# A change to a kernel

A Trainium2 kernel in Tile for eight cores. Each change is traced through the code before it is run; then its result is given, and at the end why.

## The inputs

From the reference program:

~~~python
kernel_name = 'mk_seq_postln_d1_jaxref_r4_a18bfd'
~~~

The reference program's inputs, by name, type and shape, before any split over the cores:

~~~text
L0_attn_x: bfloat16 [4, 1024, 256]
L0_attn_Wq_down: bfloat16 [256, 1024]
L0_attn_Wk_down: bfloat16 [256, 1024]
L0_attn_Wv_down: bfloat16 [256, 1024]
L0_attn_Wq_up_c: bfloat16 [64, 8]
L0_attn_Wq_up_e: bfloat16 [64, 8]
L0_attn_Wk_up_c: bfloat16 [64, 8]
L0_attn_Wk_up_e: bfloat16 [64, 8]
L0_attn_Wv_up: bfloat16 [64, 16]
L0_attn_Wc: bfloat16 [256, 256]
L0_ffn_router_w: bfloat16 [8, 256]
L0_ffn_router_b: bfloat16 [8]
L0_ffn_temperature: bfloat16 [1]
L0_ffn_wg: bfloat16 [8, 256, 512]
L0_ffn_wp: bfloat16 [8, 256, 512]
L0_ffn_wo: bfloat16 [8, 512, 256]
~~~

## The kernel

This version passes the check below.

~~~python
import math
import ml_dtypes
import numpy as np
import concourse.bass as bass
from concourse import mybir
F32 = mybir.dt.float32
BF16 = mybir.dt.bfloat16
F32R = mybir.dt.float32r
I32 = mybir.dt.int32
AF = mybir.ActivationFunctionType
ALU = mybir.AluOpType
AX = mybir.AxisListType
D_LO = 4.0e-31
D_HI = 1.0e36
def input_shard_spec():
    return {}
def _tables():
    inv = 1.0 / 10000.0 ** (np.arange(0, 8, 2, dtype=np.float32) / np.float32(8.0))
    inv8 = np.concatenate([inv, inv]).astype(np.float32)
    t = np.arange(1024, dtype=np.float32)
    ang = t[:, None] * inv8[None, :]
    sgn = np.where(np.arange(8) % 2 == 0, -1.0, 1.0).astype(np.float32)
    cs = np.concatenate([np.cos(ang), np.sin(ang) * sgn], 1).astype(np.float32)
    ident = np.eye(128, dtype=np.float32)
    kk = np.arange(128)[:, None]
    j = np.arange(128)[None, :]
    kcs = cs.reshape(8, 128, 16).transpose(1, 0, 2).reshape(128, 128)
    shift = np.round(4.0 * np.minimum(50.0, 10.0 + 34.0 * np.log2(t + 1.0) / 5.0))
    par = []
    for p in range(2):
        m = (kk <= 2 * j + p).astype(np.float32)
        own = np.array([[256 * i + 2 * jj + p for i in range(4)] for jj in range(128)])
        par.append(np.concatenate([m, m, m[:, :64], m[:, :64], cs[own].reshape(128, 64), kcs, ident, -shift[own]], 1))
    par = np.stack(par, 0)
    fb = np.concatenate([np.tile(t[None, :], (128, 1)), np.arange(128)[:, None]], 1)
    return ident.astype(ml_dtypes.bfloat16), par.astype(np.float32), fb.astype(np.float32)
def _plain(tc, nc, ins, out_d, fb_d, env):
    wk, ident, identf, kcs, ones = env["wk"], env["ident"], env["identf"], env["kcs"], env["ones"]
    layernorm = env["layernorm"]
    with (
        tc.sbuf_pool(name="fb", bufs=1) as fb,
        tc.psum_pool(name="fbp", bufs=4) as fbp,
    ):
        def ps2(dtype=F32):
            return fbp.tile([128, 1024 if dtype == F32 else 2048], dtype, name="fbps", tag="fbps")
        tab = fb.tile([128, 1025], F32, name="tab")
        nc.sync.dma_start(out=tab[:], in_=fb_d[:, :])
        ST = fb.tile([128, 48], BF16, name="fST")
        pieces = [("k_up_c", 16, 8), ("k_up_e", 24, 8), ("v_up", 32, 16), ("q_up_c", 0, 8), ("q_up_e", 8, 8)]
        for n, c0, w in pieces:
            nc.sync.dma_start(out=ST[:, c0:c0 + w], in_=ins["L0_attn_W" + n][:, :].unsqueeze(0).to_broadcast([2, 64, w]))
        WU = fb.tile([128, 3, 32], F32, name="fWU")
        nc.vector.memset(WU[:], 0.0)
        for n in range(3):
            for hh in range(2):
                sl = slice(64 * hh, 64 * hh + 64)
                nc.vector.tensor_copy(WU[sl, n, 16 * hh:16 * hh + 16], ST[sl, 16 * n:16 * n + 16])
        WCf = fb.tile([128, 2, 256], F32, name="fWC")
        nc.vector.tensor_copy(WCf[:], env["WC"][:])
        RWT = fb.tile([128, 2, 8], F32, name="fRWT")
        pt = ps2(BF16)
        for k in range(2):
            nc.tensor.transpose(pt[:, k * 8:(k + 1) * 8], env["RW"][:, k * 128:(k + 1) * 128], ident[0:8, 0:8])
        nc.vector.tensor_copy(RWT[:], pt[:, 0:16].rearrange("p (k e) -> p k e", k=2))
        X = fb.tile([128, 8, 256], BF16, name="fX")
        XT = fb.tile([128, 2, 1024], BF16, name="fXT")
        V8 = fb.tile([128, 8, 16, 16], F32, name="fV8")
        T4 = [h_[:].bitcast(F32).rearrange("p (g n) -> p g n", g=4) for h_ in env["H"]]
        X1 = fb.tile([128, 8, 256], F32, name="fX1")
        X1T = fb.tile([128, 2, 1024], BF16, name="fX1T")
        S8 = fb.tile([128, 8, 8], F32, name="fS8")
        GM = fb.tile([128, 8, 8], F32, name="fGM")
        MB = fb.tile([128, 1024], F32, name="fMB")
        row = fb.tile([128, 1], F32, name="frow")
        with tc.For_i(0, 4, 1) as b:
            nc.sync.dma_start(out=X[:], in_=ins["L0_attn_x"][bass.ds(b, 1), :, :].rearrange("o (n p) c -> p (o n) c", p=128))
            for k in range(2):
                pt = ps2(BF16)
                for n in range(8):
                    nc.tensor.transpose(pt[:, n * 128:(n + 1) * 128], X[:, n, k * 128:(k + 1) * 128], ident)
                nc.vector.tensor_copy(XT[:, k, :], pt[:, 0:1024])
            QK = fb.tile([128, 2, 8, 16, 16], F32, name="fQK", tag="fA")
            QKV = [QK[:, 0], QK[:, 1], V8[:]]
            for t, nm in enumerate("qkv"):
                wd = fb.tile([128, 2, 1024], BF16, name="fWD", tag="fWD")
                nc.sync.dma_start(out=wd[:], in_=ins["L0_attn_W%s_down" % nm].rearrange("(k p) n -> p k n", p=128))
                for m in range(8):
                    pl = ps2()
                    for hf in range(2):
                        for k in range(2):
                            nc.tensor.matmul(pl[:, hf * 512:(hf + 1) * 512], lhsT=wd[:, k, m * 128:(m + 1) * 128],
                                             rhs=XT[:, k, hf * 512:(hf + 1) * 512], start=k == 0, stop=k == 1)
                    lat = fb.tile([128, 1024], F32, name="flat", tag="big", bufs=2)
                    nc.scalar.copy(lat[:], pl[:])
                    pu = ps2()
                    for n in range(8):
                        nc.tensor.matmul(pu[:, n * 32:(n + 1) * 32], lhsT=lat[:, n * 128:(n + 1) * 128], rhs=WU[:, t, :],
                                         start=True, stop=True)
                    nc.vector.tensor_copy(QKV[t][:, :, 2 * m:2 * m + 2, :], pu[:, 0:256].rearrange("p (n h d) -> p n h d", n=8, h=2))
            for t in range(2):
                for n in range(8):
                    pad = fb.tile([128, 16, 32], F32, name="fpad", tag="fpad", bufs=2)
                    nc.vector.memset(pad[:, :, 16:32], 0.0)
                    src = QKV[t][:, n, :, :]
                    nc.vector.tensor_copy(pad[:, :, 0:8], src[:, :, 0:8])
                    nc.vector.tensor_tensor(pad[:, :, 8:16], src[:, :, 8:16], kcs[:, n, 0:8].unsqueeze(1).to_broadcast([128, 16, 8]), ALU.mult)
                    t2 = fb.tile([128, 16, 8], F32, name="ft2", tag="ft2", bufs=2)
                    e2 = src[:, :, 8:16].rearrange("p h (a two) -> p h a two", two=2)
                    o2 = t2[:].rearrange("p h (a two) -> p h a two", two=2)
                    s2 = kcs[:, n, 8:16].rearrange("p (a two) -> p a two", two=2)
                    for w in range(2):
                        nc.vector.tensor_tensor(o2[:, :, :, w], e2[:, :, :, 1 - w],
                                                s2[:, :, w].unsqueeze(1).to_broadcast([128, 16, 4]), ALU.mult)
                    nc.vector.tensor_tensor(pad[:, :, 8:16], pad[:, :, 8:16], t2[:], ALU.add)
                    pt = ps2()
                    for g in range(4):
                        nc.tensor.transpose(pt[:, g * 128:(g + 1) * 128], pad[:, 4 * g:4 * g + 4, :].rearrange("p h c -> p (h c)"), identf)
                    nc.vector.tensor_copy(T4[t][:, :, n * 128:(n + 1) * 128], pt[:, 0:512].rearrange("p (g n) -> p g n", g=4))
            nc.vector.tensor_copy(row[:], tab[:, 1024:1025])
            with tc.For_i(0, 8, 1) as i:
                QI = fb.tile([128, 4, 128], F32, name="fQI", tag="fQI")
                nc.vector.tensor_copy(QI[:], T4[0][:, :, bass.ds(i * 128, 128)])
                nc.vector.tensor_scalar(MB[:], tab[:, 0:1024], row[:, 0:1], -1e30, ALU.is_gt, ALU.mult)
                nc.vector.tensor_scalar_add(row[:], row[:], 128.0)
                Y = fb.tile([128, 256], F32, name="fY", tag="fY")
                for h in range(16):
                    g, r = h // 4, 32 * (h % 4)
                    pS = ps2()
                    for hf in range(2):
                        nc.tensor.matmul(pS[:, hf * 512:(hf + 1) * 512], lhsT=QI[r:r + 32, g, :],
                                         rhs=T4[1][r:r + 32, g, hf * 512:(hf + 1) * 512], start=True, stop=True)
                    sb = fb.tile([128, 1024], F32, name="fsb", tag="big", bufs=2)
                    nc.vector.scalar_tensor_tensor(sb[:], pS[:], 0.25, MB[:], ALU.mult, ALU.add)
                    mx = fb.tile([128, 4], F32, name="fmx", tag="fmx", bufs=2)
                    nc.vector.tensor_reduce(mx[:, 0:1], sb[:], AX.X, ALU.max)
                    nc.vector.tensor_scalar_mul(mx[:, 1:2], mx[:, 0:1], -1.0)
                    nc.scalar.activation(sb[:], sb[:], AF.Exp, bias=mx[:, 1:2])
                    nc.vector.tensor_reduce(mx[:, 2:3], sb[:], AX.X, ALU.add)
                    nc.vector.reciprocal(mx[:, 3:4], mx[:, 2:3])
                    pT = ps2()
                    for kb in range(8):
                        nc.tensor.transpose(pT[:, kb * 128:(kb + 1) * 128], sb[:, kb * 128:(kb + 1) * 128], identf)
                    PT = fb.tile([128, 1024], F32, name="fPT", tag="fPT")
                    nc.scalar.copy(PT[:], pT[:])
                    py = ps2()
                    for kb in range(8):
                        nc.tensor.matmul(py[:, 0:16], lhsT=PT[:, kb * 128:(kb + 1) * 128], rhs=V8[:, kb, h, :],
                                         start=kb == 0, stop=kb == 7)
                    nc.vector.tensor_scalar_mul(Y[:, h * 16:(h + 1) * 16], py[:, 0:16], mx[:, 3:4])
                def transposed(src, name, dtype=F32):
                    pt = ps2()
                    for k in range(2):
                        nc.tensor.transpose(pt[:, k * 128:(k + 1) * 128], src[:, k * 128:(k + 1) * 128], identf)
                    o = fb.tile([128, 2, 128], F32, name=name, tag=name)
                    nc.vector.tensor_copy(o[:], pt[:, 0:256].rearrange("p (k n) -> p k n", k=2))
                    return o
                YT = transposed(Y, "fYT")
                pw = ps2()
                for k in range(2):
                    nc.tensor.matmul(pw[:, 0:256], lhsT=YT[:, k, :], rhs=WCf[:, k, :], start=k == 0, stop=k == 1)
                pre = fb.tile([128, 256], F32, name="fpre", tag="fpre")
                nc.vector.tensor_copy(pre[:], X[:, bass.ds(i, 1), :].rearrange("p o c -> p (o c)"))
                nc.vector.tensor_tensor(pre[:], pw[:, 0:256], pre[:], ALU.add)
                x1 = fb.tile([128, 256], F32, name="fx1", tag="fx1")
                layernorm([x1[:]], [pre[:]])
                nc.vector.tensor_copy(X1[:, bass.ds(i, 1), :], x1[:].unsqueeze(1))
                xT = transposed(x1, "fxT")
                nc.vector.tensor_copy(X1T[:, :, bass.ds(i * 128, 128)], xT[:])
                pr = ps2()
                for k in range(2):
                    nc.tensor.matmul(pr[:, 0:8], lhsT=xT[:, k, :], rhs=RWT[:, k, :], start=k == 0, stop=k == 1)
                sr = fb.tile([128, 8], F32, name="fsr", tag="fsr")
                nc.vector.tensor_tensor(sr[:], pr[:, 0:8], env["RB"][:, 0:8], ALU.add)
                nc.vector.tensor_scalar_mul(sr[:], sr[:], env["ITEMP"][:, 0:1])
                nc.vector.tensor_copy(S8[:, bass.ds(i, 1), :], sr[:].unsqueeze(1))
            def sm(name, shape):
                return fb.tile([128] + shape, F32, name=name, tag=name)
            bt = lambda a: a.unsqueeze(1).to_broadcast([128, 8, 8])
            be = lambda a: a.unsqueeze(2).to_broadcast([128, 8, 8])
            R, V, T, c1, K, U = sm("fR", [8]), sm("fV", [8]), sm("fTT", [8, 8]), sm("fc1", [8]), sm("fK", [8, 8]), sm("fU", [8, 8])
            nc.vector.tensor_reduce(R[:], S8[:], AX.X, ALU.max)
            nc.vector.tensor_tensor(K[:], S8[:], be(R[:]), ALU.subtract)
            nc.scalar.activation(T[:], K[:], AF.Exp)
            nc.vector.tensor_reduce(R[:], T[:], AX.X, ALU.add)
            nc.vector.reciprocal(R[:], R[:])
            nc.vector.tensor_reduce(V[:], K[:].rearrange("p t e -> p e t"), AX.X, ALU.max)
            pc = ps2()
            nc.tensor.transpose(pc[0:8, 0:128], V[:], identf)
            nc.vector.tensor_reduce(c1[0:8, 0:1], pc[0:8, 0:128], AX.X, ALU.max)
            nc.vector.tensor_scalar_mul(c1[0:8, :], identf[0:8, 0:8], c1[0:8, 0:1])
            pb = ps2()
            nc.tensor.matmul(pb[:, 0:8], lhsT=ones[0:8, :], rhs=c1[0:8, :], start=True, stop=True)
            nc.vector.tensor_copy(V[:], pb[:, 0:8])
            nc.vector.tensor_tensor(K[:], K[:], bt(V[:]), ALU.subtract)
            nc.scalar.activation(K[:], K[:], AF.Exp)
            for it in range(3):
                if it:
                    nc.vector.tensor_tensor(T[:], K[:], bt(V[:]), ALU.mult)
                    nc.vector.tensor_reduce(R[:], T[:], AX.X, ALU.add)
                    nc.vector.reciprocal(R[:], R[:])
                nc.vector.tensor_tensor(U[:], K[:], be(R[:]), ALU.mult)
                pc = ps2()
                nc.tensor.matmul(pc[:, 0:64], lhsT=ones[:], rhs=U[:].rearrange("p t e -> p (t e)"), start=True, stop=True)
                nc.vector.tensor_reduce(V[:], pc[:, 0:64].rearrange("p (t e) -> p e t", t=8), AX.X, ALU.add)
                nc.vector.reciprocal(V[:], V[:])
            nc.vector.tensor_tensor(U[:], U[:], bt(V[:]), ALU.mult)
            top, gs, ts = sm("ftop", [8, 8]), sm("fgs", [8]), sm("fts", [8])
            nc.vector.tensor_reduce(gs[:], U[:], AX.X, ALU.add)
            nc.vector.tensor_scalar_add(gs[:], gs[:], 1e-8)
            nc.vector.reciprocal(gs[:], gs[:])
            nc.vector.tensor_tensor(U[:], U[:], be(gs[:]), ALU.mult)
            for t in range(8):
                nc.vector.max(top[:, t, :], U[:, t, :])
            nc.vector.tensor_tensor(ts[:].unsqueeze(2), top[:, :, 0:1], top[:, :, 1:2], ALU.add)
            nc.vector.tensor_scalar_add(ts[:], ts[:], 1e-8)
            nc.vector.reciprocal(ts[:], ts[:])
            nc.vector.tensor_tensor(GM[:], U[:], top[:, :, 1:2].to_broadcast([128, 8, 8]), ALU.is_ge)
            nc.vector.tensor_tensor(GM[:], GM[:], U[:], ALU.mult)
            nc.vector.tensor_tensor(GM[:], GM[:], be(ts[:]), ALU.mult)
            WO = fb.tile([128, 4, 8, 256], BF16, name="fWO", tag="fA")
            for e in range(8):
                nc.sync.dma_start(out=WO[:, :, e, :], in_=ins["L0_ffn_wo"][e].rearrange("(k p) n -> p k n", p=128))
            with tc.For_i(0, 8, 1) as i:
                xi = fb.tile([128, 2, 128], BF16, name="fxi", tag="fxi")
                nc.vector.tensor_copy(xi[:], X1T[:, :, bass.ds(i * 128, 128)])
                gi = fb.tile([128, 8], F32, name="fgi", tag="fgi")
                nc.vector.tensor_copy(gi[:], GM[:, bass.ds(i, 1), :].rearrange("p o e -> p (o e)"))
                acc = fb.tile([128, 256], F32, name="facc", tag="facc")
                nc.vector.tensor_scalar_mul(acc[:], X1[:, bass.ds(i, 1), :].rearrange("p o c -> p (o c)"), 2.0)
                for e in range(8):
                    pg = ps2()
                    for w, W in enumerate((env["WG"], env["WP"])):
                        for f in range(4):
                            for k in range(2):
                                nc.tensor.matmul(pg[:, w * 512 + f * 128:w * 512 + (f + 1) * 128], lhsT=W[:, k, e, f * 128:(f + 1) * 128],
                                                 rhs=xi[:, k, :], start=k == 0, stop=k == 1)
                    gr = fb.tile([128, 512], BF16, name="fgr", tag="fgr", bufs=2)
                    nc.scalar.activation(gr[:], pg[:, 0:512], AF.Relu)
                    hh = fb.tile([128, 512], BF16, name="fhh", tag="fhh", bufs=2)
                    nc.vector.tensor_tensor(hh[:], pg[:, 512:1024], gr[:], ALU.mult)
                    po = ps2()
                    for f in range(4):
                        nc.tensor.matmul(po[:, 0:256], lhsT=hh[:, f * 128:(f + 1) * 128], rhs=WO[:, f, e, :], start=f == 0, stop=f == 3)
                    nc.vector.scalar_tensor_tensor(acc[:], po[:, 0:256], gi[:, e:e + 1], acc[:], ALU.mult, ALU.add)
                ob = fb.tile([128, 256], BF16, name="fob", tag="fob")
                layernorm([ob[:]], [acc[:]])
                nc.sync.dma_start(out=out_d[bass.ds(b, 1), bass.ds(i * 128, 128), :].rearrange("o n c -> (o n) c"), in_=ob[:])
def kernel(tc, ins, outs):
    nc = tc.nc
    groups = [list(range(8))]
    ident_np, par_np, fb_np = _tables()
    ident_d = nc.inline_tensor(ident_np, name="ident_tab")
    fb_d = nc.inline_tensor(fb_np, name="fb_tab")
    par_d = nc.inline_tensor(par_np, name="par_tab")
    x_d = ins["L0_attn_x"]
    out_d = outs[0]
    pid = nc.partition_id()
    batch = pid // 2
    par = pid % 2
    with (
        tc.sbuf_pool(name="cst", bufs=1) as cst,
        tc.sbuf_pool(name="work", bufs=2) as wk,
    ):
        nc.scalar.preload_act_table_set("natural_log_exp_and_others")
        stc = tc.sbuf_pool(name="stp", bufs=1)
        stp = stc.__enter__()
        pp = [None]
        turn = [0, True]
        def mm(dtype=F32):
            n = 512 if dtype == F32 else 1024
            turn[0] += 1
            if turn[1] and turn[0] % 2:
                return accp.tile([128, n], dtype, name="acc", tag="acc")
            return pp[0].tile([128, n], dtype, name="mm", tag="mm")
        mm_ctx = tc.psum_pool(name="mmp", bufs=2)
        pp[0] = mm_ctx.__enter__()
        sc_ctx = tc.psum_pool(name="sc", bufs=2)
        scp = sc_ctx.__enter__()
        acc_ctx = tc.psum_pool(name="acc", bufs=2)
        accp = acc_ctx.__enter__()
        def big(dtype=F32):
            return scp.tile([128, 1024 if dtype == F32 else 2048], dtype, name="sc", tag="sc")
        warm = cst.tile([128, 512], BF16, name="warm")
        nc.vector.memset(warm[:], 0.0)
        wps = accp.tile([128, 512], F32, name="acc", tag="acc")
        for _ in range(9):
            nc.tensor.matmul(wps[:], lhsT=warm[:, 0:128], rhs=warm[:], start=True, stop=True)
        H = [cst.tile([128, 8192], BF16, name="H%d" % t) for t in range(2)]
        X = H[0][:, 6144:8192].rearrange("p (n c) -> p n c", n=8)
        WD = {n: H[0][:, 2048 * m:2048 * (m + 1)].rearrange("p (k n) -> p k n", k=2) for m, n in enumerate("kvq")}
        KP = H[1][:].rearrange("p (g n) -> p g n", g=8)
        xb = x_d[bass.ds(batch, 1), :, :].rearrange("o (n p) c -> p (o n) c", p=128)
        identt = cst.tile([128, 128], BF16, name="identt")
        wd_src = {n: ins["L0_attn_W%s_down" % n].rearrange("(k p) n -> p k n", p=128) for n in "kvq"}
        ident = identt[:]
        ST = stp.tile([128, 48], BF16, name="ST")
        def st_load(eng, n, c0, w):
            eng.dma_start(out=ST[:, c0:c0 + w], in_=ins["L0_attn_W" + n][:, :].unsqueeze(0).to_broadcast([2, 64, w]))
        nc.scalar.dma_start(out=identt[:], in_=ident_d[:, :])
        nc.sync.dma_start(out=WD["k"], in_=wd_src["k"])
        st_load(nc.scalar, "k_up_c", 16, 8)
        st_load(nc.scalar, "k_up_e", 24, 8)
        st_load(nc.scalar, "v_up", 32, 16)
        nc.sync.dma_start(out=X[:, 0:4, :], in_=xb[:, 0:4, :])
        nc.sync.dma_start(out=WD["v"], in_=wd_src["v"])
        nc.sync.dma_start(out=WD["q"], in_=wd_src["q"])
        st_load(nc.scalar, "q_up_c", 0, 8)
        st_load(nc.scalar, "q_up_e", 8, 8)
        part = cst.tile([128, 708], F32, name="part")
        nc.sync.dma_start(out=part[:], in_=par_d[bass.ds(par, 1), :, :].rearrange("o p n -> (o p) n"))
        maskt = part[:, 0:384]
        qcs = part[:, 384:448].rearrange("p (i c) -> p i c", i=4)
        kcs = part[:, 448:576].rearrange("p (i c) -> p i c", i=8)
        identf = part[:, 576:704]
        nc.sync.dma_start(out=X[:, 4:8, :], in_=xb[:, 4:8, :])
        XQ = cst.tile([128, 4, 256], BF16, name="XQ")
        xq_src = x_d[bass.ds(batch, 1), :, :].rearrange("o (i j two) c -> two j (o i) c", i=4, two=2)
        nc.scalar.dma_start(out=XQ[:], in_=xq_src[bass.ds(par, 1), :, :, :].rearrange("o j i c -> (o j) i c"))
        WC = cst.tile([128, 2, 256], BF16, name="WC")
        nc.gpsimd.dma_start(out=WC[:], in_=ins["L0_attn_Wc"].rearrange("(k p) n -> p k n", p=128))
        RW = cst.tile([8, 256], BF16, name="RW")
        nc.gpsimd.dma_start(out=RW[:], in_=ins["L0_ffn_router_w"][:, :])
        RB = cst.tile([128, 16], BF16, name="RB")
        nc.gpsimd.dma_start(out=RB[:, 0:8], in_=ins["L0_ffn_router_b"][:].unsqueeze(0).to_broadcast([128, 8]))
        nc.gpsimd.dma_start(out=RB[:, 8:9], in_=ins["L0_ffn_temperature"][:].unsqueeze(0).to_broadcast([128, 1]))
        WG = cst.tile([128, 2, 8, 512], BF16, name="WG")
        WP = cst.tile([128, 2, 8, 512], BF16, name="WP")
        for e in range(8):
            nc.sync.dma_start(out=WG[:, :, e, :], in_=ins["L0_ffn_wg"][e].rearrange("(k p) n -> p k n", p=128))
            nc.sync.dma_start(out=WP[:, :, e, :], in_=ins["L0_ffn_wp"][e].rearrange("(k p) n -> p k n", p=128))
        WU = stp.tile([128, 3, 32], BF16, name="WU")
        nc.vector.memset(WU[:], 0.0)
        for n, c0 in ((0, 16), (1, 32), (2, 0)):
            for hh in range(2):
                sl = slice(64 * hh, 64 * hh + 64)
                nc.vector.tensor_copy(WU[sl, n, 16 * hh:16 * hh + 16], ST[sl, c0:c0 + 16])
        NT = 4
        TR = [stp.tile([128, 16, 64], BF16, name="TR%d" % r) for r in range(NT + 4)]
        for r in range(NT):
            nc.vector.memset(TR[r][:, :, 48:64], 0.0)
            nc.vector.memset(TR[r][:, :, 48:49], 1.0)
        for i in range(4):
            nc.vector.memset(TR[NT + i][:, :, 49:64], 0.0)
            nc.vector.tensor_copy(TR[NT + i][:, :, 48:49], part[:, 704 + i:705 + i].unsqueeze(1).to_broadcast([128, 16, 1]))
        VA = stp.tile([128, 8, 16, 64], F32R, name="VA")
        for kb in range(8):
            nc.gpsimd.memset(VA[:, kb, :, :].bitcast(F32), 0.0)
            va = VA[:, kb, :, :].rearrange("p (r a) c -> p r a c", a=2)
            for a in range(2):
                nc.gpsimd.memset(va[:, :, a, 32 * a + 16:32 * a + 17].bitcast(F32), 1.0)
        NP = 4
        Pring = [stp.tile([128, 2, 512], F32R, name="P%d" % r) for r in range(NP)]
        ones = cst.tile([128, 128], F32, name="ones")
        nc.gpsimd.memset(ones[:], 1.0)
        epsb = cst.tile([128, 1], F32, name="epsb")
        nc.gpsimd.memset(epsb[:], 1e-5)
        XT = stp.tile([128, 2, 1024], BF16, name="XT")
        XQT = stp.tile([128, 2, 512], BF16, name="XQT")
        WKV = stp.tile([128, 2, 2, 512], BF16, name="WKV")
        WQ = stp.tile([128, 2, 2, 256], BF16, name="WQ")
        QP = stp.tile([128, 8, 512], BF16, name="QP")
        KL = [(k, l) for k in range(2) for l in range(2)]
        def xt4(dst, src):
            ps = mm(BF16)
            for k in range(2):
                for n in range(4):
                    nc.tensor.transpose(ps[:, (k * 4 + n) * 128:(k * 4 + n + 1) * 128], src[:, n, k * 128:(k + 1) * 128], ident)
            nc.vector.tensor_copy(dst, ps[:].rearrange("p (k n) -> p k n", k=2))
        def fold_t(n):
            wdt = stp.tile([128, 8, 256], BF16, name="WDT" + n, tag="WDT", bufs=2)
            ps = big(BF16)
            for m in range(8):
                for k in range(2):
                    nc.tensor.transpose(ps[:, (m * 2 + k) * 128:(m * 2 + k + 1) * 128],
                                        WD[n][:, k, m * 128:(m + 1) * 128], ident)
            for q in range(2):
                eng = nc.vector.tensor_copy if q == 0 else nc.scalar.copy
                eng(wdt[:, q * 4:(q + 1) * 4, :], ps[:, q * 1024:(q + 1) * 1024].rearrange("p (m c) -> p m c", m=4))
            return wdt
        def fold_m(wdt, u, dst):
            ps = mm()
            for k in range(2):
                for m in range(8):
                    nc.tensor.matmul(ps[:, k * 256 + m * 32:k * 256 + (m + 1) * 32], lhsT=wdt[:, m, k * 128:(k + 1) * 128],
                                     rhs=WU[:, u, :], start=True, stop=True)
            p3 = ps[:].rearrange("p (k c) -> p k c", k=2)
            nc.scalar.copy(dst[:, :, 0, :], p3)
            nc.vector.tensor_tensor(dst[:, :, 1, :], p3, dst[:, :, 0, :], ALU.subtract)
        tr = [0, 0]
        def project(isq, i):
            ps = mm() if isq or i >= 4 else big()[:, 0:512]
            if isq:
                for n, (k, l) in enumerate(KL):
                    nc.tensor.matmul(ps[:, 0:256], lhsT=XQT[:, k, i * 128:(i + 1) * 128], rhs=WQ[:, k, l, :], start=n == 0, stop=n == 3)
                cs, dst = qcs[:, i, :], QP[:, :, i * 128:(i + 1) * 128]
            else:
                for n, (k, l) in enumerate(KL):
                    nc.tensor.matmul(ps[:, 0:512], lhsT=XT[:, k, i * 128:(i + 1) * 128], rhs=WKV[:, k, l, :], start=n == 0, stop=n == 3)
                cs, dst = kcs[:, i, :], KP[:, :, i * 128:(i + 1) * 128]
            yield
            src = ps[:, 0:256].rearrange("p (h d) -> p h d", h=16)
            f = wk.tile([128, 16, 16], F32, name="f32", bufs=4)
            t2 = wk.tile([128, 16, 8], F32, name="t2", bufs=4)
            nc.scalar.copy(f[:, :, 0:8], src[:, :, 0:8])
            nc.vector.tensor_tensor(f[:, :, 8:16], src[:, :, 8:16], cs[:, 0:8].unsqueeze(1).to_broadcast([128, 16, 8]), ALU.mult)
            e2 = src[:, :, 8:16].rearrange("p h (a two) -> p h a two", two=2)
            o2 = t2[:].rearrange("p h (a two) -> p h a two", two=2)
            s2 = cs[:, 8:16].rearrange("p (a two) -> p a two", two=2)
            for w in range(2):
                nc.vector.tensor_tensor(o2[:, :, :, w], e2[:, :, :, 1 - w], s2[:, :, w].unsqueeze(1).to_broadcast([128, 16, 4]), ALU.mult)
            nc.gpsimd.tensor_tensor(f[:, :, 8:16], f[:, :, 8:16], t2[:], ALU.add)
            if not isq:
                pv = ps[:, 256:512].rearrange("p (r a d) -> p r a d", a=2, d=16)
                va = VA[:, i, :, :].rearrange("p (r a) c -> p r a c", a=2)
                nc.scalar.copy(va[:, :, 0, 0:16], pv[:, :, 0, :])
                nc.scalar.copy(va[:, :, 1, 32:48], pv[:, :, 1, :])
            yield
            T = TR[NT + i] if isq else TR[tr[0] % NT]
            tr[0] += 0 if isq else 1
            lo, dup = (16, 32) if isq else (32, 16)
            his = T[:, :, 0:2 * dup].rearrange("p h (s c) -> p s h c", s=2)[:, :, :, 0:16]
            nc.scalar.copy(his, f[:].unsqueeze(1).to_broadcast([128, 2, 16, 16]))
            yield
            nc.gpsimd.tensor_tensor(T[:, :, lo:lo + 16], f[:], T[:, :, 0:16], ALU.subtract)
            yield
            ps = mm(BF16)
            for p in range(8):
                nc.tensor.transpose(ps[:, p * 128:(p + 1) * 128], T[:, 2 * p:2 * p + 2, :].rearrange("p h c -> p (h c)"), ident)
            yield
            pv = ps[:].rearrange("p (g n) -> p g n", g=8)
            tr[1] += 1
            if tr[1] % 3:
                nc.vector.tensor_copy(dst, pv)
            else:
                nc.scalar.copy(dst, pv)
            yield
        def together(gens):
            while gens:
                nxt = []
                for g_ in gens:
                    try:
                        next(g_)
                        nxt.append(g_)
                    except StopIteration:
                        pass
                gens = nxt
                yield
        def skew(gens):
            gens, active = list(gens), []
            while gens or active:
                if gens:
                    active.append(gens.pop(0))
                for g_ in list(active):
                    if next(g_, "end") == "end":
                        active.remove(g_)
                yield
        def run(gen):
            for _ in gen:
                pass
        def xq(hf):
            nc.gpsimd.tensor_copy(XQT[:, :, hf * 256:(hf + 1) * 256].unsqueeze(3),
                                  XT[:, :, hf * 512:(hf + 1) * 512].rearrange("p k (j two) -> p k j two", two=2)[:, :, :, bass.ds(par, 1)])
        wk_t = fold_t("k")
        xt4(XT[:, :, 0:512], X[:, 0:4, :])
        fold_m(wk_t, 0, WKV[:, :, :, 0:256])
        wv_t = fold_t("v")
        xq(0)
        fold_m(wv_t, 1, WKV[:, :, :, 256:512])
        wq_t = fold_t("q")
        fold_m(wq_t, 2, WQ)
        run(skew([project(0, 0), project(0, 1), project(1, 0), project(1, 1), project(0, 2), project(0, 3)]))
        xt4(XT[:, :, 512:1024], X[:, 4:8, :])
        xq(1)
        RWT = cst.tile([128, 2, 8], BF16, name="RWT")
        ITEMP = cst.tile([128, 1], F32, name="ITEMP")
        def router_setup():
            ps = mm(BF16)
            for k in range(2):
                nc.tensor.transpose(ps[:, k * 8:(k + 1) * 8], RW[:, k * 128:(k + 1) * 128], ident[0:8, 0:8])
            nc.vector.tensor_copy(RWT[:], ps[:, 0:16].rearrange("p (k e) -> p k e", k=2))
            nc.vector.tensor_scalar_max(ITEMP[:], RB[:, 8:9], 0.1)
            nc.vector.reciprocal(ITEMP[:], ITEMP[:])
        X1 = cst.tile([128, 4, 256], F32, name="X1")
        X1T = cst.tile([128, 2, 512], BF16, name="X1T")
        S = cst.tile([128, 40], F32, name="S")
        DEN = cst.tile([128, 64], F32, name="DEN")
        def layernorm(outs_, ins_):
            n = len(outs_)
            st = wk.tile([128, n, 6], F32, name="bn%d" % n)
            mv = wk.tile([128, n, 2], F32, name="mv%d" % n)
            for j in range(n):
                nc.vector.bn_stats(st[:, j, :], ins_[j])
            for j in range(n):
                nc.vector.bn_aggr(mv[:, j, :], st[:, j, :])
            rs = wk.tile([128, n], F32, name="rs%d" % n)
            nc.scalar.activation(rs[:].unsqueeze(2), mv[:, :, 1:2], AF.Ln, bias=epsb[:])
            nc.scalar.activation(rs[:], rs[:], AF.Exp, scale=-0.5)
            for j in range(n):
                nc.vector.tensor_scalar(outs_[j], ins_[j], mv[:, j, 0:1], rs[:, j:j + 1], ALU.subtract, ALU.mult)
        def post(hf, YT):
            i0 = 2 * hf
            pss = [mm(), mm()]
            for j in range(2):
                for p in range(8):
                    nc.tensor.transpose(pss[j][:, p * 64:(p + 1) * 64], YT[:, p, j * 128:(j + 1) * 128], identf[0:64, 0:64])
            yield
            yf = wk.tile([128, 2, 256], F32, name="yf", bufs=1)
            rc = wk.tile([128, 32], F32, name="rc")
            den = DEN[:, i0 * 16:(i0 + 2) * 16]
            for j in range(2):
                av = pss[j][:].rearrange("p (h d) -> p h d", h=16)
                nc.vector.tensor_copy(den[:, j * 16:(j + 1) * 16].unsqueeze(2), av[:, :, 16:17])
                nc.vector.reciprocal(rc[:, j * 16:(j + 1) * 16], den[:, j * 16:(j + 1) * 16])
                nc.vector.tensor_tensor(yf[:, j, :].rearrange("p (h d) -> p h d", h=16), av[:, :, 0:16],
                                        rc[:, j * 16:(j + 1) * 16].unsqueeze(2).to_broadcast([128, 16, 16]), ALU.mult)
            yield
            y = wk.tile([128, 2, 2, 256], BF16, name="y", bufs=1)
            nc.scalar.copy(y[:, 0], yf[:])
            nc.vector.tensor_tensor(y[:, 1], yf[:], y[:, 0], ALU.subtract)
            yield
            ps = mm(BF16)
            for j in range(2):
                for n, (k, l) in enumerate(KL):
                    nc.tensor.transpose(ps[:, (j * 4 + n) * 128:(j * 4 + n + 1) * 128], y[:, l, j, k * 128:(k + 1) * 128], ident)
            yT = wk.tile([128, 1024], BF16, name="yT", bufs=1)
            nc.vector.tensor_copy(yT[:], ps[:])
            yield
            ps = mm()
            for j in range(2):
                for n, (k, l) in enumerate(KL):
                    nc.tensor.matmul(ps[:, j * 256:(j + 1) * 256], lhsT=yT[:, (j * 4 + n) * 128:(j * 4 + n + 1) * 128],
                                     rhs=WC[:, k, :], start=n == 0, stop=n == 3)
            pre = wk.tile([128, 2, 256], F32, name="pre", bufs=1)
            nc.vector.tensor_tensor(pre[:], ps[:].rearrange("p (j c) -> p j c", j=2), XQ[:, i0:i0 + 2, :], ALU.add)
            yield
            layernorm([X1[:, i0 + j, :] for j in range(2)], [pre[:, j, :] for j in range(2)])
            yield
            x16 = wk.tile([128, 2, 2, 256], BF16, name="x16", bufs=1)
            x1v = X1[:, i0:i0 + 2, :]
            nc.scalar.copy(x16[:, 0], x1v)
            nc.vector.tensor_tensor(x16[:, 1], x1v, x16[:, 0], ALU.subtract)
            nc.gpsimd.tensor_tensor(x1v, x1v, x1v, ALU.add)
            yield
            ps = mm(BF16)
            for l in range(2):
                for k in range(2):
                    for j in range(2):
                        n = (l * 2 + k) * 2 + j
                        nc.tensor.transpose(ps[:, n * 128:(n + 1) * 128], x16[:, l, j, k * 128:(k + 1) * 128], ident)
            nc.vector.tensor_copy(X1T[:, :, hf * 256:(hf + 1) * 256], ps[:, 0:512].rearrange("p (k n) -> p k n", k=2))
            xlT = wk.tile([128, 512], BF16, name="xlT", bufs=1)
            nc.vector.tensor_copy(xlT[:], ps[:, 512:1024])
            yield
            ps = mm()
            for j in range(2):
                for n, (k, l) in enumerate(KL):
                    lw = X1T[:, k, hf * 256 + j * 128:hf * 256 + (j + 1) * 128] if l == 0 else xlT[:, k * 256 + j * 128:k * 256 + (j + 1) * 128]
                    nc.tensor.matmul(ps[:, j * 8:(j + 1) * 8], lhsT=lw, rhs=RWT[:, k, :], start=n == 0, stop=n == 3)
            sr = S[:, i0 * 8:(i0 + 2) * 8]
            nc.vector.tensor_tensor(sr.rearrange("p (j e) -> p j e", j=2), ps[:, 0:16].rearrange("p (j e) -> p j e", j=2),
                                    RB[:, 0:8].unsqueeze(1).to_broadcast([128, 2, 8]), ALU.add)
            nc.vector.tensor_scalar_mul(sr, sr, ITEMP[:, 0:1])
            yield
        gpt = [mm]
        def gp(hf):
            for e in range(8):
                for fp in range(2):
                    pair = []
                    for W in (WG, WP):
                        ps = gpt[0]()
                        for f in range(2):
                            for k in range(2):
                                nc.tensor.matmul(ps[:, f * 256:(f + 1) * 256], lhsT=W[:, k, e, (2 * fp + f) * 128:(2 * fp + f + 1) * 128],
                                                 rhs=X1T[:, k, hf * 256:(hf + 1) * 256], start=k == 0, stop=k == 1)
                        pair.append(ps)
                    gr = wk.tile([128, 512], BF16, name="gr")
                    nc.scalar.activation(gr[:], pair[0][:], AF.Relu)
                    o = (e * 4 + 2 * fp) * 256
                    nc.vector.tensor_tensor(H[hf][:, o:o + 512], pair[1][:], gr[:], ALU.mult)
                    yield
        pr = [0]
        def attention(hf, scp, accp, YT, filler):
            c = 4 * hf
            units = [([(kb, 0) for kb in range(n, n + 2)], 0, 0) for n in range(0, c, 2)]
            units.append(([(c + 2, 128), (c, 0)], 0, 256))
            units.append(([(c + 3, 192), (c + 1, 64)], 256, 128))
            if hf:
                units = [units[0], units[2], units[3], units[1]]
            nu = len(units)
            accs = {}
            def scores(p, u):
                blocks, m0, mw = units[u]
                sc = big()[:].rearrange("p (a n) -> p a n", a=2)
                cols = 0
                offs = []
                for kb, qo in blocks:
                    for a in range(2):
                        nc.tensor.matmul(sc[:, a, cols:cols + 256 - qo], lhsT=KP[64 * a:64 * a + 64, p, kb * 128:(kb + 1) * 128],
                                         rhs=QP[64 * a:64 * a + 64, p, hf * 256 + qo:hf * 256 + 256], start=True, stop=True)
                    offs.append(cols)
                    cols += 256 - qo
                P = Pring[pr[0] % NP]
                pr[0] += 1
                nc.scalar.activation(P[:, :, 0:cols], sc[:, :, 0:cols], AF.Exp, scale=0.25)
                if mw:
                    nc.vector.tensor_tensor(P[:, :, 0:mw], P[:, :, 0:mw].bitcast(F32),
                                            maskt[:, m0:m0 + mw].unsqueeze(1).to_broadcast([128, 2, mw]), ALU.mult)
                return p, u, P, offs
            def values(p, u, P, offs):
                if u == 0:
                    accs[p] = accp.tile([128, 512], F32, name="acc", tag="acc")[0:64, :]
                acc = accs[p]
                mms = [(kb, qo, o, a) for (kb, qo), o in zip(units[u][0], offs) for a in range(2)]
                if u == 0:
                    mms.sort(key=lambda z: z[1])
                for n, (kb, qo, o, a) in enumerate(mms):
                    nc.tensor.matmul(acc[:, qo:256], lhsT=VA[:, kb, 2 * p + a, :], rhs=P[:, a, o:o + 256 - qo],
                                     start=u == 0 and n == 0, stop=u == nu - 1 and n == len(mms) - 1)
                if u == nu - 1:
                    nc.vector.tensor_copy(YT[:, p, :], acc[:, 0:256])
                if u == nu - 1 or u == nu // 2 - 1:
                    next(filler, None)
            todo = []
            order = [(p, u) for p in range(8) for u in range(nu)]
            step = 2
            for n in range(0, len(order), step):
                fresh = [scores(p, u) for p, u in order[n:n + step]]
                for item in todo:
                    values(*item)
                todo = fresh
            for item in todo:
                values(*item)
            return filler
        def chain(*gens):
            for g_ in gens:
                yield from g_
        if True:
            YT = [stp.tile([64, 8, 256], F32, name="YT%d" % hf, tag="YT") for hf in range(2)]
            turn[1] = False
            fill = skew([project(0, 4), project(0, 5), project(1, 2), project(1, 3), project(0, 6), project(0, 7)])
            attention(0, scp, accp, YT[0], fill)
            run(fill)
            router_setup()
            fill = chain(post(0, YT[0]), gp(0))
            gpa = attention(1, scp, accp, YT[1], fill)
            post_b = post(1, YT[1])
            next(post_b)
        acc_ctx.__exit__(None, None, None)
        sc_ctx.__exit__(None, None, None)
        gp_ctx = tc.psum_pool(name="gpp", bufs=4)
        gpp = gp_ctx.__enter__()
        gpt[0] = lambda: gpp.tile([128, 512], F32, name="gp", tag="gp")
        man = tc.manual_schedule(engines={mybir.EngineType.DVE})
        man.__enter__()
        for _ in post_b:
            next(gpa, None)
        stc.__exit__(None, None, None)
        hp_ = tc.sbuf_pool(name="hp", bufs=1)
        hpool = hp_.__enter__()
        WO = hpool.tile([128, 4, 8, 256], BF16, name="WO")
        for e in range(8):
            nc.sync.dma_start(out=WO[:, :, e, :], in_=ins["L0_ffn_wo"][e].rearrange("(k p) n -> p k n", p=128))
        SX = cst.tile([128, 48], F32, name="SX")
        EV = cst.tile([128, 8, 48], F32, name="EV")
        GM = cst.tile([128, 4, 8], F32, name="GM")
        FLAG = cst.tile([1, 1], I32, name="FLAG")
        sk_ctx = tc.psum_pool(name="sk", bufs=1)
        skp = sk_ctx.__enter__()
        small = [0]
        def sm(shape):
            small[0] += 1
            return wk.tile([128] + shape, F32, name="sm%d" % small[0], bufs=1)
        def sinkhorn():
            sn = SX[:, 0:32].rearrange("p (t e) -> p t e", t=4)
            s3 = S[:, 0:32].rearrange("p (t e) -> p t e", t=4)
            rm, E1 = sm([4]), sm([4, 8])
            nc.vector.tensor_reduce(rm[:], s3, AX.X, ALU.max)
            nc.vector.tensor_tensor(sn, s3, rm[:].unsqueeze(2).to_broadcast([128, 4, 8]), ALU.subtract)
            nc.scalar.activation(E1[:], sn, AF.Exp)
            cm = sm([8])
            nc.vector.tensor_reduce(cm[:], sn.rearrange("p t e -> p e t"), AX.X, ALU.max)
            pc = skp.tile([128, 512], F32, name="skps", tag="skps")
            nc.tensor.transpose(pc[0:8, 0:128], cm[:], identf)
            yield
            ok, ok2 = sm([64]), sm([64])
            nc.vector.tensor_scalar(ok[:], DEN[:], D_LO, None, ALU.is_ge)
            nc.vector.tensor_scalar(ok2[:], DEN[:], D_HI, None, ALU.is_le)
            c1 = sm([8])
            nc.vector.tensor_reduce(c1[0:8, 0:1], pc[0:8, 0:128], AX.X, ALU.max)
            nc.vector.tensor_scalar_mul(c1[0:8, :], identf[0:8, 0:8], c1[0:8, 0:1])
            pb = skp.tile([128, 512], F32, name="skps", tag="skps")
            nc.tensor.matmul(pb[:, 0:8], lhsT=ones[0:8, :], rhs=c1[0:8, :], start=True, stop=True)
            nc.vector.tensor_reduce(SX[:, 32:36], E1[:], AX.X, ALU.add)
            nc.vector.reciprocal(SX[:, 32:36], SX[:, 32:36])
            nc.vector.tensor_tensor(ok[:], ok[:], ok2[:], ALU.mult)
            ok3 = sm([32])
            nc.vector.tensor_scalar(ok3[:], S[:, 0:32], 0.0, 0.0, ALU.mult, ALU.is_equal)
            nc.vector.tensor_tensor(ok[:, 0:32], ok[:, 0:32], ok3[:], ALU.mult)
            nc.vector.tensor_reduce(SX[:, 44:45], ok[:], AX.X, ALU.min)
            nc.vector.memset(SX[:, 45:48], 0.0)
            nc.vector.tensor_copy(SX[:, 36:44], pb[:, 0:8])
            yield
            with tc.collective(replica_groups=groups, shared_outs=[EV[:]], sems=1) as cc:
                (recv,) = cc.sems
                n = cc.remote_dma_broadcast_einops(EV[:], SX[:], remote_sem=recv, repeat="R p f -> S p R f")
                cc.wait_inc(recv, n, acquire=[EV[:]])
            yield
            yield
            yield
            other = nc.s_assert_within(pid + 1 - 2 * par, 0, 7)
            ev = EV[:, bass.ds(other, 1), :].rearrange("p o c -> p (o c)")
            cmx = sm([8])
            nc.vector.tensor_tensor(cmx[:], ev[:, 36:44], SX[:, 36:44], ALU.max)
            R = sm([8])
            nc.vector.tensor_copy(R[:, 4:8], ev[:, 32:36])
            nc.vector.tensor_copy(R[:, 0:4], SX[:, 32:36])
            K = sm([8, 8])
            cb = cmx[:].unsqueeze(1).to_broadcast([128, 4, 8])
            nc.vector.tensor_tensor(K[:, 0:4, :], sn, cb, ALU.subtract)
            nc.vector.tensor_tensor(K[:, 4:8, :], ev[:, 0:32].rearrange("p (t e) -> p t e", t=4), cb, ALU.subtract)
            nc.scalar.activation(K[:], K[:], AF.Exp)
            yield
            for it in range(3):
                U = sm([8, 8])
                nc.vector.tensor_tensor(U[:], K[:], R[:].unsqueeze(2).to_broadcast([128, 8, 8]), ALU.mult)
                ps = skp.tile([128, 512], F32, name="skps", tag="skps")
                nc.tensor.matmul(ps[:, 0:64], lhsT=ones[:], rhs=U[:].rearrange("p t e -> p (t e)"), start=True, stop=True)
                yield
                V = sm([8])
                nc.vector.tensor_reduce(V[:], ps[:, 0:64].rearrange("p (t e) -> p e t", t=8), AX.X, ALU.add)
                nc.vector.reciprocal(V[:], V[:])
                if it == 2:
                    break
                T = sm([8, 8])
                nc.vector.tensor_tensor(T[:], K[:], V[:].unsqueeze(1).to_broadcast([128, 8, 8]), ALU.mult)
                yield
                R = sm([8])
                nc.vector.tensor_reduce(R[:], T[:], AX.X, ALU.add)
                nc.vector.reciprocal(R[:], R[:])
            G = sm([4, 8])
            nc.vector.tensor_tensor(G[:], U[:, 0:4, :], V[:].unsqueeze(1).to_broadcast([128, 4, 8]), ALU.mult)
            yield
            top = sm([4, 8])
            for i in range(4):
                nc.vector.max(top[:, i, :], G[:, i, :])
            gs, ts = sm([4]), sm([4])
            nc.vector.tensor_reduce(gs[:], G[:], AX.X, ALU.add)
            nc.vector.tensor_tensor(ts[:].unsqueeze(2), top[:, :, 0:1], top[:, :, 1:2], ALU.add)
            nc.vector.tensor_scalar(gs[:], gs[:], 1e-8, 1e-16, ALU.mult, ALU.add)
            nc.vector.tensor_tensor(GM[:], G[:], top[:, :, 1:2].to_broadcast([128, 4, 8]), ALU.is_ge)
            nc.vector.tensor_tensor(ts[:], ts[:], gs[:], ALU.add)
            nc.vector.tensor_tensor(GM[:], GM[:], G[:], ALU.mult)
            nc.vector.reciprocal(ts[:], ts[:])
            nc.vector.tensor_tensor(GM[:], GM[:], ts[:].unsqueeze(2).to_broadcast([128, 4, 8]), ALU.mult)
            yield
            okr = sm([1])
            nc.vector.tensor_reduce(okr[:], EV[:, :, 44:45].rearrange("p r o -> p (r o)"), AX.X, ALU.min)
            ps = skp.tile([128, 512], F32, name="skps", tag="skps")
            nc.tensor.matmul(ps[0:1, 0:1], lhsT=okr[:], rhs=ones[:, 0:1], start=True, stop=True)
            nc.vector.tensor_scalar(FLAG[:], ps[0:1, 0:1], 127.5, None, ALU.is_lt)
            yield
        sink = sinkhorn()
        next(sink)
        gpb = chain(gpa, gp(1))
        for _ in sink:
            next(gpb, None)
        run(gpb)
        man.__exit__(None, None, None)
        OUTB = [hpool.tile([128, 256], BF16, name="OUTB%d" % t) for t in range(4)]
        EO = [hpool.tile([128, 8, 256], BF16, name="EO%d" % t) for t in range(4)]
        for t in range(4):
            for e in range(8):
                ps = gpt[0]()
                for f in range(4):
                    o = (e * 4 + f) * 256 + (t % 2) * 128
                    nc.tensor.matmul(ps[:, 0:256], lhsT=H[t // 2][:, o:o + 128], rhs=WO[:, f, e, :],
                                     start=f == 0, stop=f == 3)
                nc.vector.scalar_tensor_tensor(X1[:, t, :], ps[:, 0:256], GM[:, t, e:e + 1], X1[:, t, :], ALU.mult, ALU.add)
            layernorm([OUTB[t][:]], [X1[:, t, :]])
            with tc.collective(replica_groups=groups, shared_outs=[EO[t][:]], sems=1) as cc:
                (recv,) = cc.sems
                n = cc.remote_dma_broadcast_einops(EO[t][:], OUTB[t][:], remote_sem=recv, repeat="R p f -> S p R f")
                cc.wait_inc(recv, n, acquire=[EO[t][:]])
            nc.sync.dma_start(
                out=out_d.rearrange("b (i j par) c -> i j b (par c)", i=4, par=2)[t],
                in_=EO[t][:].rearrange("j (b par) c -> j b (par c)", par=2))
        sk_ctx.__exit__(None, None, None)
        gp_ctx.__exit__(None, None, None)
        hp_.__exit__(None, None, None)
        mm_ctx.__exit__(None, None, None)
        with tc.If(nc.values_load(FLAG[0:1, 0:1], min_val=0, max_val=1) != 0):
            _plain(tc, nc, ins, out_d, fb_d, dict(cst=cst, wk=wk, ident=ident, identf=identf, kcs=kcs, WC=WC, RW=RW, RB=RB,
                                                  WG=WG, WP=WP, ones=ones, ITEMP=ITEMP, layernorm=layernorm, H=H))
~~~

## The check

Each version is built for the chip and then run in the instruction-level simulator with its race detector on. The run must end, and the outputs must be finite and agree with the reference within bounds. A version can fail by a data race, a semaphore race, a deadlock, NaN or inf, wrong values, a read of memory that it has not written, or a refusal by the build. The simulator fills memory that was never written with NaN and refuses most reads of bytes that still belong to an earlier tile. Tile gives a tile its slot at its first write; tiles of one tag take their slots in the order in which the code first writes them, while other ready work may be reordered; a deadlock over slots is found when the kernel is built.

## Change 1, to the kernel above

~~~diff
--- before.py
+++ after.py
@@ -573,10 +573,8 @@
                                 nc.tensor.matmul(ps[:, f * 256:(f + 1) * 256], lhsT=W[:, k, e, (2 * fp + f) * 128:(2 * fp + f + 1) * 128],
                                                  rhs=X1T[:, k, hf * 256:(hf + 1) * 256], start=k == 0, stop=k == 1)
                         pair.append(ps)
-                    gr = wk.tile([128, 512], BF16, name="gr")
-                    nc.scalar.activation(gr[:], pair[0][:], AF.Relu)
                     o = (e * 4 + 2 * fp) * 256
-                    nc.vector.tensor_tensor(H[hf][:, o:o + 512], pair[1][:], gr[:], ALU.mult)
+                    nc.vector.scalar_tensor_tensor(H[hf][:, o:o + 512], pair[0][:], 0.0, pair[1][:], ALU.max, ALU.mult)
                     yield
         pr = [0]
         def attention(hf, scp, accp, YT, filler):
~~~

### Trace

1. One hunk, inside `gp(hf)`.
   - Removed: the tile `gr = wk.tile([128, 512], BF16, name="gr")` and the ScalarE Relu that filled it from `pair[0]`.
   - Removed: the VectorE `tensor_tensor` that multiplied `pair[1]` by `gr` into `H[hf][:, o:o + 512]`.
   - Added: one VectorE `scalar_tensor_tensor` with in0 `pair[0][:]`, scalar 0.0, in1 `pair[1][:]`, ops max then mult, and the same output slice.
   - Touched: pool tag "gr" of `wk`, and the PSUM tiles of tag "mm" (later "gp").

2. Arithmetic and shapes. Both inputs are [128, 512] fp32, one 2 KiB bank each, and the output is [128, 512] bf16 in SBUF. The value is max(g, 0.0) * p. The old form rounded relu(g) to bf16 before the product and the new one does not, so the intended value is slightly more precise. `H` spans 8192 columns. First trip e=0, fp=0 gives o=0, columns 0..511. Middle trip e=4, fp=1 gives o=(16+2)*256=4608, up to 5119. Last trip e=7, fp=1 gives o=(28+2)*256=7680, up to 8191. The slices are unchanged and in bounds.

3. Argument order. Existing calls read `scalar_tensor_tensor(acc[:], po[:, 0:256], gi[:, e:e + 1], acc[:], ALU.mult, ALU.add)`, that is out, in0, scalar, in1, op0, op1. The new call follows this form. An immediate scalar is also used in `_plain`: `pS[:], 0.25, MB[:]`. The form is well made.

4. Slots: can holding two PSUM tiles into one instruction deadlock? With `gpt = [mm]` during `attention(1, ...)`, `turn[1] = False`, so `mm` takes only pool "mmp" with bufs=2. `pair[0]` takes one slot and `pair[1]` the other. Both could already be live together before, with one slot each. Now both are released by a single VectorE instruction, which waits only for TensorE matmuls that already have their slots. The next trip's first matmul waits for that release, with no cycle. After `gpt[0]` is switched, tag "gp" has 4 slots, two trips' worth. Slots do not block.

5. Waits going with the removed block. The Relu made ScalarE wait for the matmuls of `pair[0]`, and the multiply made VectorE wait for ScalarE and `pair[1]`. The new instruction reads both PSUM tiles directly, so Tile derives both TensorE-to-VectorE dependencies. The reuse of either bank waits on this reader. The `manual_schedule` for DVE fixes instruction order on VectorE, and the new instruction sits where the multiply sat. No reader of `gr` in `gp` is left over; `_plain` has its own "fgr". No ordering is lost.

6. Operand legality. Where do in0 and in1 lie? `ps = gpt[0]()` supplies both. `mm` returns `pp[0].tile(...)` or `accp.tile(...)`, both from `tc.psum_pool`; the later lambda returns `gpp.tile`, also a PSUM pool. So both tensor inputs of one VectorE instruction are in PSUM, on every trip, for hf=0 and hf=1.

7. Is that allowed? On its PSUM page the Trainium skill allows a VectorE instruction no more than a single tensor operand out of PSUM; a second one comes back as zeros on trn2, with no error from the chip. The exemption for pointer scalars does not cover this, as both are full [128, 512] streams; the match-pair exemption names other instructions. The old form kept the rule, because `gr` lived in SBUF and only `pair[1]` was in PSUM.

8. Do other VectorE two-tensor instructions here break it? `p3` with `dst[:, :, 0, :]`, `pw[:, 0:256]` with `pre[:]`, `av` with `rc`, `ps` with `XQ`, `ps[:, 0:256]` with `X1[:, t, :]`: each has one PSUM side only. The new line alone has two.

9. Consequence. The operand placement is static, so a build-time operand check can see it. Were it let through and executed as on the chip, in1 would read as 0, `H` would be all zeros, and the FFN contribution would vanish from `X1`, giving finite wrong values. The printed code does not show the builder's check itself; the skill page speaks of silicon reporting nothing.

10. Weighing. Slots, order, shapes and arithmetic hold. The one fault is certain on every trip: two PSUM tensor inputs to one VectorE instruction. A refusal of an operand combination the hardware rules disallow would come before any run; wrong values from a zeroed second operand is the second possibility. The forecast is a refusal at build.

Verdict before the run: the build refuses it (chance of passing: 10 in 100).

### Result

The version was refused by the build.

~~~text
AssertionError: scalar_tensor_tensor: in0 and in1 cannot both be in PSUM; an instruction reads at most one non-scalar input from PSUM (copy one to SBUF first)
~~~

## Why change 1 failed

Another version passed the same check. Against the failing version:

~~~diff
--- before.py
+++ after.py
@@ -573,8 +573,10 @@
                                 nc.tensor.matmul(ps[:, f * 256:(f + 1) * 256], lhsT=W[:, k, e, (2 * fp + f) * 128:(2 * fp + f + 1) * 128],
                                                  rhs=X1T[:, k, hf * 256:(hf + 1) * 256], start=k == 0, stop=k == 1)
                         pair.append(ps)
+                    gr = wk.tile([128, 512], BF16, name="gr")
+                    nc.scalar.activation(gr[:], pair[0][:], AF.Relu)
                     o = (e * 4 + 2 * fp) * 256
-                    nc.vector.scalar_tensor_tensor(H[hf][:, o:o + 512], pair[0][:], 0.0, pair[1][:], ALU.max, ALU.mult)
+                    nc.vector.tensor_tensor(H[hf][:, o:o + 512], pair[1][:], gr[:], ALU.mult)
                     yield
         pr = [0]
         def attention(hf, scp, accp, YT, filler):
@@ -688,6 +690,7 @@
             nc.vector.tensor_scalar_mul(c1[0:8, :], identf[0:8, 0:8], c1[0:8, 0:1])
             pb = skp.tile([128, 512], F32, name="skps", tag="skps")
             nc.tensor.matmul(pb[:, 0:8], lhsT=ones[0:8, :], rhs=c1[0:8, :], start=True, stop=True)
+            yield
             nc.vector.tensor_reduce(SX[:, 32:36], E1[:], AX.X, ALU.add)
             nc.vector.reciprocal(SX[:, 32:36], SX[:, 32:36])
             nc.vector.tensor_tensor(ok[:], ok[:], ok2[:], ALU.mult)
@@ -760,6 +763,7 @@
         sink = sinkhorn()
         next(sink)
         gpb = chain(gpa, gp(1))
+        next(gpb, None)
         for _ in sink:
             next(gpb, None)
         run(gpb)
~~~

The rule comes from the message: in `scalar_tensor_tensor`, "in0 and in1 cannot both be in PSUM", since an instruction reads at most one non-scalar input from there. The Trainium skill's PSUM page states the same limit for VectorE.

The cause is the new line `nc.vector.scalar_tensor_tensor(H[hf][:, o:o + 512], pair[0][:], 0.0, pair[1][:], ALU.max, ALU.mult)`. Both members of `pair` come from `ps = gpt[0]()`. That is `mm`, which returns a tile of a `psum_pool`, or later the lambda over `gpp`, also a `psum_pool`. So in0 and in1 are both [128, 512] fp32 PSUM streams; the 0.0 is an immediate and not a tensor input. The fault holds for each of the 16 trips of either `gp(hf)`, so the build stops at the first `gp` instruction of this kind that is traced.

In the passing kernel `nc.scalar.activation(gr[:], pair[0][:], AF.Relu)` carried the gate half into the SBUF tile `gr`, so the VectorE multiply read only `pair[1]` from PSUM. The repair restores `gr`, that activation and the `tensor_tensor` with `pair[1][:], gr[:]`. This cures the fault, because the second PSUM operand is gone; nothing is masked. The two other added lines, a `yield` in `sinkhorn` and `next(gpb, None)` before its loop, only change how `gp` is interleaved with `sinkhorn` and leave the operands of this instruction alone.

On a chip. The build refuses this version, so no program exists and nothing reaches a chip.

The trace in hindsight. The forecast was right. Steps 6 and 7 decided it: they trace both inputs to `psum_pool` tiles and apply the one-PSUM-input rule. The columns of step 2 recount correctly: 0 to 511, 4608 to 5119 and 7680 to 8191 of 8192. The slots of step 4 recount as well: two in "mmp" while `turn[1] = False`, four in "gp".

Step 9 left open whether the builder tests the operand placement; the message settles that it does, by an assertion on this instruction. Step 5 leaned on a guess that `manual_schedule` fixes VectorE order, since its code is not printed; the verdict did not rest on it. The trace named no second fault.

To carry over. When an edit fuses a ScalarE evacuation and a VectorE operation into one VectorE instruction, trace each tensor input to its pool and count those in PSUM: more than one is refused, though an immediate scalar does not count.
